# A change to a kernel

A Trainium2 kernel in raw Bass. Each change is traced through the code before it is run; then its result is given, and at the end why.

## The inputs

From the reference program:

~~~python
kernel_name = 'mk_sandwich_d2_jaxref_r8_7d4318'
~~~

The reference program's inputs, by name, type and shape:

~~~text
L0_attn_hidden_states: float32 [4, 256, 512]
L0_attn_W_in: float32 [2048, 512]
L0_attn_conv_w: float32 [1024, 4]
L0_attn_conv_b: float32 [1024]
L0_attn_W_x: float32 [64, 1024]
L0_attn_W_dt: float32 [1024, 32]
L0_attn_b_dt: float32 [1024]
L0_attn_A_log: float32 [1024, 16]
L0_attn_D: float32 [1024]
L0_attn_W_out: float32 [512, 1024]
L0_ffn_gate_w: int32 [1376, 512]
L0_ffn_gate_s: float32 [1376]
L0_ffn_up_w: int32 [1376, 512]
L0_ffn_up_s: float32 [1376]
L0_ffn_down_w: int32 [512, 1376]
L0_ffn_down_s: float32 [512]
L1_attn_Wq: float32 [4096, 512]
L1_attn_Wkr: float32 [512, 512]
L1_attn_Wdk: float32 [512, 512]
L1_attn_Wupk: float32 [512, 512]
L1_attn_Wupv: float32 [1024, 512]
L1_attn_Wo: float32 [512, 4096]
L1_ffn_w1: float32 [1792, 512]
L1_ffn_mean_w1: float32 [1792, 512]
L1_ffn_w2: float32 [512, 1792]
L1_ffn_mean_w2: float32 [512, 1792]
L1_ffn_w3: float32 [1792, 512]
L1_ffn_mean_w3: float32 [1792, 512]
~~~

## The kernel

This version passes the check below. Parts that the changes do not touch are left out, as marked.

~~~python
import numpy as np
import concourse.bass as bass
from concourse import mybir
F32 = mybir.dt.float32
F32R = mybir.dt.float32r
I32 = mybir.dt.int32
ALU = mybir.AluOpType
ACT = mybir.ActivationFunctionType
AX_X = mybir.AxisListType.X
P = 128
BATCH, SEQ, DM = 4, 256, 512
TOK = BATCH * SEQ
TT = TOK // P
KM = DM // P
HALF = 512
D_IN, N_ST, K_CONV, RANK = 1024, 16, 4, 32
KI = D_IN // P
NX = RANK + 2 * N_ST
# ... lines 19 to 21 left out
HEADS, GROUPS, HD = 32, 8, 128
HPG = HEADS // GROUPS
QT = SEQ // P
# ... lines 25 to 38 left out
KB = 1024
class Places:
    def __init__(self, nc, tag, start, end):
        self.nc, self.tag, self.at, self.end = nc, tag, start, end
    def __call__(self, name, shape, dt=F32):
# ... lines 44 to 48 left out
class Stretches:
    def __init__(self, nc, *stretches):
        self.places = [Places(nc, f"stretch{i}", a, b) for i, (a, b) in enumerate(stretches)]
    def __call__(self, name, shape, dt=F32):
        size = int(np.prod(shape[1:])) * 4
        for p in self.places:
            if p.at + size <= p.end:
                return p(name, shape, dt)
        raise ValueError(f"no room for {name}")
# ... lines 58 to 66 left out
def at_least(eng, sem, value):
    if isinstance(value, int) and value <= 0:
        return
    eng.wait_ge(sem, value)
# ... lines 71 to 82 left out
def f32(ap):
    return ap.bitcast(F32)
# ... lines 85 to 88 left out
def load_inputs(nc, M, x_in, consts):
    signals = Signals(nc)
    loaded = signals("inputs_loaded")
    made = signals("small_consts_made")
    with nc.Block() as block:
# ... lines 94 to 101 left out
        @block.gpsimd
        def _(pool):
            nc.gpsimd.memset(M.half[:, :], -0.5).then_inc(made, 1)
            nc.gpsimd.memset(M.ones[:, :], 1.0).then_inc(made, 1)
# ... lines 106 to 112 stand in the diff
    split_w, split_wl = sem("w_hi"), sem("w_lo")
    gated, h_hi, h_lo = sem("hidden_gated"), sem("hidden_hi"), sem("hidden_lo")
    h_first = sem("hidden_first")
    next_in, next_hi, next_lo = sem("next_weights_in"), sem("next_weights_hi"), sem("next_weights_lo")
    y_ready, scaled = sem("y_ready"), sem("y_scaled")
# ... lines 118 to 122 left out
    ahead_in, x_in = sem("ahead_in"), [sem(f"x_in{i}") for i in range(len(x_loads))]
    transposed, x_hi, x_lo, stored = sem("transposed"), sem("x_hi"), sem("x_lo"), sem("stored")
    if proj:
        if halves is None:
            wh, wl = [[place(f"{n}{k}", [P, DM], F32R)[:, :] for k in range(K)] for n in ("wh", "wl")]
        else:
# ... lines 129 to 134 stand in the diff
    xn = [place(f"xn{i}", [P, DM]) for i in range(2)]
    ident = M.const[:, C_ID:C_ID + P]
    ps_y = [M.ps[:, 2 * i + 1, :] for i in range(2)]
# ... lines 138 to 143 stand in the diff
        return ps_y[s]
    def x_of(t):
        return M.x[:, t, :]
    with nc.Block() as block:
        @block.sync
        def _(sp):
            for i, (_, dst, src) in enumerate(x_loads):
                sp.dma_start(dst, src).then_inc(x_in[i], 16)
            for i, (dst, src) in enumerate(ahead):
                sp.dma_start(dst, src).then_inc(next_in if i < len(next_split) else ahead_in, 16)
            for t in range(TT if store else 0):
                sp.wait_ge(x_new, t + 1)
                sp.dma_start(last_out[t * P:(t + 1) * P, :], M.x[:, t, :]).then_inc(stored, 16)
            if store:
                sp.wait_ge(stored, 16 * TT)
            if ahead:
                at_least(sp, next_in, 16 * len(next_split))
                sp.wait_ge(ahead_in, 16 * (len(ahead) - len(next_split)))
        @block.tensor
        def _(pe):
            def next_product(i):
                bank, split, hi, lo = next_products[i]
                pe.wait_ge(next_hi, split + 1)
                pe.wait_ge(next_lo, split + 1)
                at_least(pe, x_lo, TT // 2)
                for k in range(KM):
                    for j, (w, x) in enumerate(((hi, M.xh), (hi, M.xl), (lo, M.xh))):
                        nc.tensor.matmul(M.ps[:, bank, :], w(k), x[:, k, 0:HALF], start=(k == 0 and j == 0),
                                         stop=(k == KM - 1 and j == 2))
            def transposes(t, s):
                at_least(pe, xn_ready, t + 1)
                at_least(pe, x_lo, t - 1)
                for c in range(KM):
# ... lines 177 to 183 stand in the diff
                            pe.wait_ge(h_hi, 1)
                        nc.tensor.matmul(ps_y[s], hh[s][:, k, :], wh[k], start=(k == 0), stop=False)
                    for k in range(K):
                        nc.tensor.matmul(ps_y[s], hh[s][:, k, :], wl[k], start=False, stop=False)
                    pe.wait_ge(h_lo, 1)
                    for k in range(K):
# ... lines 190 to 205 stand in the diff
                if not store and t >= lag:
                    transposes(t - lag, (t - lag) % 2)
            for t in range(TT + (0 if store else lag)):
                step(t, t % 2)
            for i in range(2, len(next_products)):
                next_product(i)
# ... lines 212 to 218 stand in the diff
                    src = hg[s][:, :, :]
                nc.scalar.activation(hh[s][:, :, :], src, ACT.Copy).then_inc(h_hi, 1)
            def x_high(t, s):
                at_least(act, transposed, t + 1)
                nc.scalar.activation(M.xh[:, :, cols(t, P)], ps_t[s].rearrange("p (c q) -> p c q", c=KM), ACT.Copy).then_inc(x_hi, 1)
            def y_norm(t, s):
                act.wait_ge(y_shift, t + 1)
                nc.scalar.activation(ps_y[s], ps_y[s], ACT.Identity, scale=small[:, s, 9:10],
                                     bias=small[:, s, 10:11]).then_inc(y_normed, 1)
            def x_norm(t, s):
                act.wait_ge(x_shift, t + 1)
                at_least(act, transposed, t - 1)
# ... lines 231 to 237 stand in the diff
                if proj and not store and 0 <= t - 1 < TT:
                    x_norm(t - 1, 1 - s)
                if proj and t < TT:
                    y_norm(t, s)
                if 0 <= t - 2 < len(next_split):
# ... lines 243 to 249 stand in the diff
                hidden_hi(0, 0)
                for k in range(K):
                    nc.scalar.activation(wh[k], w_raw[:, k, :], ACT.Copy).then_inc(split_w, 1)
# ... lines 253 to 255 left out
        def _(pool):
            def gating(t, s):
                if gate is not None and t < TT:
                    at_least(pool, h_lo, t - 1)
                    nc.gpsimd.tensor_tensor(hg[s][:, :, :], hidden(t, s), gate(t, s),
# ... lines 261 to 268 stand in the diff
                nc.gpsimd.tensor_tensor(small[:, s, out:out + 1], small[:, s, col:col + 1], M.half[:, :],
                                        ALU.pow).then_inc(done, 1)
            to_new = 0 if proj or norm_only else 1
            def step(t, s):
                if not norm_only and t < TT:
                    rstd(y_var, y_rstd, 9, t, s, 8)
                if proj and t + 2 < TT:
                    hidden_low(t + 2, s)
                if not store and 0 <= t - to_new < TT:
# ... lines 278 to 284 stand in the diff
                    hidden_low(0, 0)
                else:
                    pool.wait_ge(h_lo, 1)
# ... lines 288 to 292 left out
        def _(dve):
            def x_norm(t, s):
                at_least(dve, x_rstd, t + 1)
                at_least(dve, transposed, t - 1)
                nc.vector.tensor_scalar(xn[s][:, :], x_of(t), small[:, s, 22:23], small[:, s, 25:26],
                                        ALU.subtract, ALU.mult).then_inc(xn_ready, 1)
            def x_low(t, s):
                dve.wait_ge(x_hi, t + 1)
                nc.vector.tensor_tensor(M.xl[:, :, cols(t, P)], ps_t[s].rearrange("p (c q) -> p c q", c=KM),
# ... lines 302 to 308 stand in the diff
                    at_least(dve, scaled, t + 1)
                nc.vector.bn_stats(small[:, s, 0:6], y).then_inc(y_stats, 1)
                at_least(dve, y_stats, t + 1)
# ... lines 312 to 324 left out
            def add_y(t, s):
                at_least(dve, y_normed, t + 1)
                nc.vector.tensor_tensor(x_of(t), ps_y[s], x_of(t), ALU.add).then_inc(x_new, 1)
            def residual(t, s):
                at_least(dve, y_rstd, t + 1)
                at_least(dve, x_new, t)
                nc.vector.tensor_scalar(tmp[:, :], y_of(t, s), small[:, s, 6:7], small[:, s, 9:10],
                                        ALU.subtract, ALU.mult).then_inc(y_normed, 1)
# ... lines 333 to 348 left out
            def step_proj(t):
# ... lines 350 to 360 left out
                if 0 <= t - 3 < len(next_split):
                    raw, hi, lo = next_split[t - 3]
                    dve.wait_ge(next_hi, t - 2)
                    nc.vector.tensor_tensor(lo, raw, f32(hi), ALU.subtract).then_inc(next_lo, 1)
            def step(t):
                if not norm_only and t < TT:
                    y_moments_of(t, t % 2)
                if not (store or norm_only) and 0 <= t - to_norm < TT:
                    x_norm(t - to_norm, (t - to_norm) % 2)
                if 0 <= t - to_new < TT:
                    if not norm_only:
                        residual(t - to_new, (t - to_new) % 2)
                    if not store:
                        x_moments_of(t - to_new, (t - to_new) % 2)
                if norm_only and 0 <= t - to_norm < TT:
# ... lines 376 to 382 stand in the diff
                for k in range(K):
                    dve.wait_ge(split_w, k + 1)
                    nc.vector.tensor_tensor(wl[k], w_raw[:, k, :], f32(wh[k]), ALU.subtract).then_inc(split_wl, 1)
            for t in range(TT + max(to_norm, to_low)):
                if proj:
# ... lines 388 to 391 left out
def widen_phase(nc, tag, M, place, F, kind, raw_dram, base_dram=None, hidden=None,
                x_conv=None, gate=None, scales=None, coeff=None, second=None, diff=None, raw=None, base=None, ahead=(), next_w=None, begun=None):
    signals = Signals(nc)
    sem = lambda n: signals(f"{tag}_{n}")
# ... lines 396 to 402 left out
    WC = 2 * KM * P
    RC = WC + DM if kind == "diff" else WC
    done = 0 if begun is None else 2
    if begun is None:
        wh = [place(f"wh{i}", [P, 2, KM, P], F32R) for i in range(2)]
        wl = [place(f"wl{i}", [P, 2, KM, P], F32R) for i in range(2)]
    else:
        wh, wl = begun
# ... lines 411 to 415 left out
        at, held = place.at, F * DM * 4
# ... lines 417 to 419 left out
        place.at = at + held
# ... lines 421 to 423 left out
        M.next_halves = [next_wh[:, k, :] for k in range(F)], [next_wl[:, k, :] for k in range(F)]
        M.next_range = at, at + held
# ... lines 426 to 430 left out
    ps = [[M.ps[:, 4 * s + 2 * a:4 * s + 2 * a + 2, :].rearrange("p a c -> p (a c)") for a in range(2)] for s in range(2)]
    with nc.Block() as block:
        @block.sync
        def _(sp):
# ... lines 435 to 450 left out
            for dst, src in ahead:
                sp.dma_start(dst, src).then_inc(ahead_in, 16)
            if ahead:
                sp.wait_ge(ahead_in, 16 * len(ahead))
# ... lines 455 to 475 left out
        def _(act):
            def prepare(f, s):
                if kind == "diff":
# ... lines 479 to 481 left out
                    src = full[s][:, 0:WC]
                else:
                    at_least(act, raw_in[s], (f - s) * 8)
                    src = raw[s][:, 0:WC]
# ... lines 486 to 497 left out
            def step(f, s):
# ... lines 499 to 504 left out
                if kind == "ssm":
                    at_least(act, prod, 2 * f + 1)
                    at_least(act, first_done, f - 1)
                    nc.scalar.activation(mid[s][:, :], ps[s][0], ACT.Identity, bias=M.vec[:, bass.ds(f + V_CB, 1)],
                                         scale=M.vec[:, bass.ds(f * K_CONV + V_CW + K_CONV - 1, 1)]).then_inc(tap, 1)
# ... lines 510 to 515 left out
                else:
# ... lines 517 to 520 left out
                    nc.scalar.activation(m[:, :], ps[s][0], ACT.Silu, scale=sc).then_inc(first_done, 1)
# ... lines 522 to 532 left out
        def _(pool):
            def lows(f, s):
# ... lines 535 to 537 left out
                src = full[s][:, 0:WC] if kind == "diff" else raw[s][:, 0:WC]
                nc.gpsimd.tensor_tensor(flat(wl[s]), src, f32(flat(wh[s])), ALU.subtract).then_inc(w_lo, 1)
            def difference(f, s):
                at_least(pool, raw_in[s], (f - s) * 16)
                at_least(pool, w_lo, f - 1)
                nc.gpsimd.tensor_tensor(full[s][:, :], raw[s][:, :], base[s][:, :], ALU.subtract).then_inc(w_diff, 1)
            def step(f, s):
# ... lines 545 to 548 left out
                if diff is not None and exists(f, N_SUMS):
                    at_least(pool, d_in[s], (f - s) * 48 + 96)
                    for a in range(3):
                        nc.gpsimd.tensor_tensor(dw[s][:, a, :], dw[s][:, a, :], dm[s][:, a, :], ALU.subtract).then_inc(d_sub, 1)
# ... lines 553 to 558 left out
        def _(dve):
            def int_lows(f, s):
                at_least(dve, w_hi, f + 1 - done)
                nc.vector.tensor_tensor(flat(wl[s]), raw[s][:, :], f32(flat(wh[s])), ALU.subtract).then_inc(w_lo, 1)
            def next_lows(f):
                for k in rows_at[f]:
                    dve.wait_ge(next_hi, k + 1)
                    nc.vector.tensor_tensor(next_wl[:, k, :], next_raw[:, k, :], f32(next_wh[:, k, :]), ALU.subtract).then_inc(next_lo, 1)
            def whole(f, s):
                at_least(dve, w_sign, f + 1)
                for a, lo, hi in ((0, 0, WC // 2), (1, WC // 2, WC), (2, WC, RC)):
                    src = full[s][:, lo:hi]
# ... lines 571 to 573 left out
            def step(f, s):
# ... lines 575 to 580 left out
                if kind == "ssm":
                    m = mid[s][:, :].rearrange("p (b t) -> p b t", b=BATCH)
                    src = ps[s][0].rearrange("p (b t) -> p b t", b=BATCH)
# ... lines 584 to 588 left out
                else:
# ... lines 590 to 592 left out
                    nc.vector.scalar_tensor_tensor(hidden[:, bass.ds(f, 1), :].rearrange("p a c -> p (a c)"), ps[s][1],
# ... lines 594 to 596 left out
                    if done and diff is not None and isinstance(f, int) and f >= 7:
# ... lines 598 to 601 left out
                int_lows(0, 0)
            paired_steps(dve, F, step, tail=tail)
            if kind != "ssm":
                dve.wait_ge(second_done, F)
# ... lines 606 to 612 stand in the diff
    NT = NC * PAIRS
    OWN_AT = (1, 4)
    BANK, DECAY = (0, 1, 2, 3, 0, 4, 2, 3, 1, 4, 0, 3, 2, 4), (0, 1, 2, 0, 1, 2, 0, 1, 2, 3, 0, 1, 2, 3)
    CW = NC * SEQ
# ... lines 617 to 622 stand in the diff
    inflow_pool, inflow_pe, decayed, scanned = sem("inflow_pool"), sem("inflow_pe"), sem("decayed"), sem("scanned")
    decayed_first, y_copied, y_back = sem("decayed_first"), sem("y_copied"), sem("y_back")
    weighted, weighted_pool = sem("weighted"), sem("weighted_pool")
    summed, summed_pool, finished, skip_ready = sem("summed"), sem("summed_pool"), sem("finished"), sem("skip_ready")
    gated = sem("gated")
# ... lines 628 to 648 left out
    halves = [slice(h * HALF, (h + 1) * HALF) for h in range(2)]
# ... lines 650 to 659 left out
    ps_y = M.ps[:, 7, 0:SEQ]
# ... lines 661 to 674 left out
    def scans_by(s, p):
        return s * (PAIRS + 1) + p + 2
# ... lines 677 to 686 left out
    with nc.Block() as block:
        @block.sync
        def _(sp):
            def rows(b, dst, n, k):
                return dst, bc_dram[b:b + 1, n:n + k, :].broadcast_to((P, k, SEQ))
            def load(b):
                sp.wait_ge(inflow_pool, b * KI)
                sp.dma_start(*rows(b, bm[:, :, :], 0, NC)).then_inc(b_in, 16)
                for h in range(SLOTS):
                    sp.wait_ge(weighted_pool, b * KI * SLOTS - 2 + h)
                    sp.dma_start(*rows(b, cm[:, 4 * h:4 * h + 4, :], N_ST + 4 * h, 4)).then_inc(c_in[h], 16)
                    if h < OWN:
                        sp.wait_ge(weighted, b * KI * OWN - 1 + h)
                        n = 4 * SLOTS + NC * h
                        sp.dma_start(*rows(b, cm[:, n:n + NC, :], N_ST + n, NC)).then_inc(c_own_in[h], 16)
            sp.wait_ge(normed, 2)
            for b in range(BATCH):
                sp.dma_start(bc_dram[b, :, :], ssm[RANK:NX, b * SEQ:(b + 1) * SEQ]).then_inc(stored, 16)
            sp.wait_ge(stored, 16 * BATCH)
            sp.dma_start(bm[:, :, :], bc_dram[0:1, 0:NC, :].broadcast_to((P, NC, SEQ))).then_inc(bm_in, 16)
# ... lines 707 to 715 stand in the diff
            def drive(s, r):
                at_least(pool, u_flipped, s - 1)
                nc.gpsimd.tensor_tensor(u[r], flat_dt[:, cols(s, SEQ)], flat_x[:, cols(s, SEQ)], ALU.mult).then_inc(u_ready, 1)
            def inflow(s, r, b):
                at_least(pool, b_in, b * 16)
                at_least(pool, summed_pool, (s - 2) * SLOTS + 1)
                pool.wait_ge(u_ready, s + 1)
                nc.gpsimd.tensor_tensor(by_state(half_slot(r, 0)), bm[:, :, :],
                                        u[r].rearrange("p (a t) -> p a t", a=1).broadcast_to((P, NC, SEQ)),
                                        ALU.mult).then_inc(inflow_pool, 1)
            def gating(s):
                pool.wait_ge(finished, s + 1)
                nc.gpsimd.tensor_tensor(flat_x[:, cols(s, SEQ)], flat_x[:, cols(s, SEQ)], flat_gate[:, cols(s, SEQ)],
                                        ALU.mult).then_inc(gated, 1)
            def weigh(s, r, h, b):
# ... lines 731 to 734 left out
                pool.wait_ge(scanned, scans_by(s, (0, 3, 6)[h]))
                nc.gpsimd.tensor_tensor(slot[h][r], slot[h][r], weights(4 * h, 4), ALU.mult).then_inc(weighted_pool, 1)
# ... lines 737 to 766 left out
            pool.wait_ge(gated, TILES)
        @block.scalar
        def _(act):
            def keep(s):
                act.wait_ge(summed_pool, (s + 1) * SLOTS)
                at_least(act, y_back, s)
                nc.scalar.activation(y_kept, ps_y, ACT.Copy).then_inc(y_copied, 1)
            def finish(s):
                act.wait_ge(y_back, s + 1)
                nc.scalar.activation(flat_x[:, cols(s, SEQ)], ps_back, ACT.Copy).then_inc(finished, 1)
            def turn(s, r):
                act.wait_ge(u_flipped, s + 1)
                nc.scalar.activation(ut[r], ps_u, ACT.Copy).then_inc(u_turned, 1)
            def skip(s, r):
                nc.scalar.activation(xd[r], flat_x[:, cols(s, SEQ)], ACT.Identity,
                                     scale=M.vec[:, bass.ds(s + V_D, 1)]).then_inc(skip_ready, 1)
            def decays(s, bank, first, signal):
                for n in range(NC):
                    ins = nc.scalar.activation(by_state(bank)[:, n, 1:SEQ], flat_dt[:, bass.ds(s * SEQ + 1, SEQ - 1)], ACT.Exp,
                                               scale=M.vec[:, bass.ds(s * N_ST + V_AL + first + n, 1)])
                ins.then_inc(signal, 1)
            def decay_start(s):
                at_least(act, scanned, scans_by(s - 1, -1))
                decays(s, decay_first, 0, decayed_first)
            def decay_pair(s, r, p):
                at_least(act, scanned, scans_by(*last_use(DECAY, s, r, p)))
                decays(s, decay_of(r, p), STATES_OF[p], decayed)
            def diagonals(b, p):
                if not isinstance(p, int) or p < PAIRS:
                    at_least(act, inflow_pe, (b - 1) * KI * PAIRS)
                    for t in range(QT):
                        for n in range(NC):
# ... lines 799 to 804 stand in the diff
                    first = isinstance(s, int) and s == 0
                    last = final(b, r, switch)
                    decay_pair(s, r, 3)
# ... lines 808 to 815 left out
                        finish(s - 1)
                    if not last:
                        decay_start(s + 1)
# ... lines 819 to 824 stand in the diff
            def magnitude(i):
                h, f = i // KI, i % KI
                act.wait_ge(pre, i + 1)
# ... lines 828 to 836 left out
            def root(h):
                act.wait_ge(eps_added, h + 1)
                nc.scalar.activation(sq[:, halves[h]], sq[:, halves[h]], ACT.Sqrt).then_inc(rooted, 1)
            nc.scalar.activation(M.vec[:, V_AL:V_D], M.vec[:, V_AL:V_D], ACT.Exp).then_inc(a_exp, 1)
            for h in range(2):
                act.wait_ge(raw_ready, h + 1)
                nc.scalar.activation(sq[:, halves[h]], ps_x[:, halves[h]], ACT.Square).then_inc(squared, 1)
                nc.scalar.activation(raw[:, halves[h]], ps_x[:, halves[h]], ACT.Copy).then_inc(kept, 1)
# ... lines 845 to 851 left out
            for i in range(KI, PIECES):
                if i == KI + 2:
                    act.wait_ge(b_flipped, 1)
                    nc.scalar.activation(b_turned[:, :].rearrange("p (i n) -> p i n", n=NT), ps_b[:, :, B_OWN:B_OWN + NT],
                                         ACT.Copy).then_inc(b_kept, 1)
# ... lines 857 to 861 left out
            for i, f in enumerate(LOG_ORDER):
# ... lines 863 to 868 left out
            turn(0, 0)
            act.wait_ge(dt_done, KI)
            decay_start(0)
# ... lines 872 to 877 stand in the diff
        def _(dve):
            def recur_first(s, r):
                dve.wait_ge(inflow_pool, s + 1)
                dve.wait_ge(decayed_first, s + 1)
                nc.vector.tensor_tensor_scan(half_slot(r, 0), decay_first, half_slot(r, 0), 0.0, ALU.mult, ALU.add).then_inc(scanned, 1)
            def recur(s, r, p):
                dve.wait_ge(inflow_pe, s * PAIRS + p + 1)
                dve.wait_ge(decayed, s * PAIRS + p + 1)
                out = state_of(r, p)
                if p in slot_of:
                    h = slot_of[p] // 2
                    at_least(dve, summed_pool, (s - (2 if h == 0 else 1)) * SLOTS + h + 1)
                    out = half_slot(r, slot_of[p])
                nc.vector.tensor_tensor_scan(out, decay_of(r, p), state_of(r, p), 0.0, ALU.mult, ALU.add).then_inc(scanned, 1)
# ... lines 892 to 894 left out
            def weigh(s, r, i):
                dve.wait_ge(scanned, scans_by(s, OWN_AT[i]))
                nc.vector.tensor_tensor(own[i], state_of(r, OWN_AT[i]), weights(4 * SLOTS + NC * i, NC), ALU.mult).then_inc(weighted, 1)
# ... lines 898 to 920 left out
            def mean_eps(h):
                dve.wait_ge(mean_ready, h + 1)
                nc.vector.tensor_scalar(sq[:, halves[h]], ps_m[:, halves[h]], RMS_EPS, None, ALU.add).then_inc(eps_added, 1)
            def normalise(h):
                dve.wait_ge(rooted, h + 1)
                nc.vector.reciprocal(sq[:, halves[h]], sq[:, halves[h]]).then_inc(inverse, 1)
                dve.wait_ge(inverse, h + 1)
                dve.wait_ge(kept, h + 1)
                nc.vector.tensor_tensor(ssm[0:NX, halves[h]], raw[:, halves[h]], sq[:, halves[h]], ALU.mult).then_inc(normed, 1)
# ... lines 930 to 940 left out
            for i, f in enumerate(LOG_ORDER):
# ... lines 942 to 944 left out
            dve.wait_ge(dt_done, KI)
            dve.wait_ge(cm_in, 16)
            for d in [decay_first] + decay:
# ... lines 948 to 953 stand in the diff
                pe.wait_ge(u_ready, s + 1)
                at_least(pe, u_turned, s)
                at_least(pe, finished, s - 2)
                for t in range(QT):
                    mm = nc.tensor.transpose(ps_u[:, t * P:(t + 1) * P], u[r][:, t * P:(t + 1) * P], ident)
                mm.then_inc(u_flipped, 1)
            def inflow(s, r, p, b):
                if p == 0:
                    at_least(pe, diag_made, b * PAIRS)
# ... lines 963 to 981 left out
            def slot_sums(s, r, h):
                pe.wait_ge(weighted_pool, s * SLOTS + h + 1)
# ... lines 984 to 991 left out
            def back(s):
                pe.wait_ge(y_copied, s + 1)
                at_least(pe, finished, s)
                pe.wait_ge(u_turned, min(s + 3, TILES) if isinstance(s, int) else s + 3)
# ... lines 996 to 1025 left out
            def mean(h):
                pe.wait_ge(squared, h + 1)
                nc.tensor.matmul(ps_m[:, halves[h]], block_mean[:, :], sq[:, halves[h]], start=True, stop=True).then_inc(mean_ready, 1)
# ... lines 1029 to 1037 left out
            for i in range(PIECES):
# ... lines 1039 to 1049 left out
                nc.tensor.matmul(ps_dt[i % 4], wdt[:, f * P:(f + 1) * P], ssm[:, halves[h]], start=True, stop=True).then_inc(pre, 1)
            pe.wait_ge(b_kept, 1)
            flip(0, 0)
            pe.wait_ge(diag_first, QT)
            inflow(0, 0, 0, 0)
# ... lines 1055 to 1064 stand in the diff
    sem = lambda n: signals(f"kv_{n}")
    R = ROPE_HALF
    NF, VC = 3 * KM, GROUPS * HD
    BUFS = 4
# ... lines 1069 to 1072 left out
    RING = 3
# ... lines 1074 to 1081 left out
    split = len(items) - RING
# ... lines 1083 to 1085 left out
    ps = [M.ps[:, 2 * s:2 * s + 2, :].rearrange("p a c -> p (a c)") for s in range(BUFS)]
# ... lines 1087 to 1092 left out
    with nc.Block() as block:
        @block.sync
        def _(sp):
            for it, (kind, i) in enumerate(items):
# ... lines 1097 to 1099 left out
                src, dst = (w_kv[:, i * KM * P:(i + 1) * KM * P], raw[it % RING][:, 0:KM * P]) if kind == "step" else (w_v[:, i, :], raw[it % RING][:, :])
                sp.dma_start(dst, src).then_inc(raw_in[it % RING], 16)
            sp.wait_ge(w_lo, split)
# ... lines 1103 to 1106 left out
        def _(pe):
# ... lines 1108 to 1123 left out
            nc.tensor.matmul(M.ps[:, 7, 0:3], M.ones[:, :], M.row_sums[:, :], start=True, stop=True).then_inc(total, 1)
# ... lines 1125 to 1139 left out
            pe.wait_ge(w_lo, split)
# ... lines 1141 to 1151 left out
        def _(act):
            def high(it):
# ... lines 1154 to 1157 left out
                src, hi, _ = weight(it)
                nc.scalar.activation(hi, src, ACT.Copy).then_inc(w_hi, 1)
            def evacuate(f):
                act.wait_ge(prod, f + 1)
                src = ps[f % BUFS]
                if f >= NF:
                    if f == NF + TT // 2:
                        act.wait_ge(rotated, 4 * KM)
                    nc.scalar.activation(V[:, f - NF, :], src, ACT.Copy).then_inc(v_kept, 1)
                elif kinds[f] == "latent":
                    nc.scalar.activation(ch[:, f, :], src, ACT.Copy).then_inc(c_hi, 1)
# ... lines 1169 to 1188 left out
        def _(pool):
            def low(it):
                pool.wait_ge(w_hi, it - RING + 1)
                src, hi, lo = weight(it)
# ... lines 1193 to 1207 left out
        def _(dve):
# ... lines 1209 to 1218 left out
            for f in range(NF):
                src = ps[f % BUFS]
# ... lines 1221 to 1236 left out
def attention_mlp_phase(nc, M, place, raw, wqh, wql, K, V, acc, wq, wo, w_mlp, b_mlp, hidden, down, mid,
                        mw_raw, mw_base, mwh, mwl, xn, down_halves):
    signals = Signals(nc)
    sem = lambda n: signals(f"att_{n}")
# ... lines 1241 to 1258 left out
    prod, gated, kept = sem("mlp_products"), sem("mlp_gated"), sem("mlp_hidden_kept")
# ... lines 1260 to 1262 left out
    WC = 2 * KM * P
# ... lines 1264 to 1306 left out
    with nc.Block() as block:
# ... lines 1308 to 1482 left out
        def _(act):
# ... lines 1484 to 1547 left out
            def gate(f):
# ... lines 1549 to 1875 left out
def program(nc, D, out, stop_after=None, taps=None):
    M = type("Memory", (), {})()
    M.ps = nc.alloc_psum_tensor("psum", [P, 8, HALF], F32)
    base = (nc.sbuf_base + 31) // 32 * 32
    end = nc.sbuf_usable_end // 32 * 32
    resident = Places(nc, "res", base, base + 6 * KB)
    M.const = resident("const", [P, C_END])
    M.ones = resident("ones", [P, P])
    M.half = resident("half", [P, 1])
    M.diff_sums = resident("diff_sums", [P, 3, N_SUMS])
    M.row_sums = resident("row_sums", [P, 3])
    M.coeff = resident("coeff", [P, 3])
    z = resident.at
    at = lambda tag, kb: Places(nc, tag, z + kb * KB, end)
    M.x = at("tok", 0)("x", [P, TT, DM])
    opnd = at("opnd", 16)
    M.xh, M.xl = opnd("xh", [P, KM, TOK], F32R), opnd("xl", [P, KM, TOK], F32R)
    M.scratch32 = at("scratch", 16)("s", [P, 8 * TOK])
    mamba = at("ssm", 48)
    x_conv = mamba("x_conv", [P, BATCH, KI * SEQ])
    gate = mamba("gate", [P, BATCH, KI * SEQ])
    dt = mamba("dt", [P, BATCH, KI * SEQ])
    M.vec = mamba("vec", [P, V_END])
    free = (mamba.at - z + KB - 1) // KB
    par = at("par", free)
    wx, wdt, block_mean = par("wx", [P, KI, NX]), par("wdt", [P, D_IN]), par("block_mean", [NX, NX])
    ssm_in = at("in", free + 8)
    in_raw = [ssm_in(f"raw{i}", [P, 2 * KM * P]) for i in range(2)]
    w_res = at("w_out", 116)("w", [P, KI, DM])
    scan_places = at("scan", free + 19)
    bm, cm = scan_places("bm", [P, 2, SEQ]), scan_places("cm", [P, N_ST, SEQ])
    b_turned = scan_places("b_turned", [P, TT * (N_ST - 2)])
    diag = scan_places("diag", [P, QT, N_ST - 2, P]), at("diag_odd", free)("diag", [P, QT, N_ST - 2, P])
    more_decay = [at("decays", free + 15 + 2 * i)(f"decay{i}", [P, HALF]) for i in range(2)]
    top = 190
    gu = at("gu", top)
# ... lines 1912 to 1917 left out
    RC = (2 * KM * P + DM)
    def step_weights(buffers, dram, width):
        return [(b[:, 0:width], dram[:, i * width:(i + 1) * width]) for i, b in enumerate(buffers)]
    load_inputs(nc, M, D["x"], D["const"])
    if stop_after == "load": return M
    tokens = D["x"].rearrange("(t p) c -> p t c", p=P)
    finish_phase(nc, "n0", M, at("n0", free), 0, norm_only=True,
                 x_loads=[(t, M.x[:, t:u, :], tokens[:, t:u, :]) for t, u in ((1, 2), (2, 4), (4, TT))],
                 ahead=step_weights(in_raw, D["w_in"], 2 * KM * P) + [(M.vec[:, :], D["vec"]), (M.const[:, P:], D["const"][:, P:])])
    if stop_after == "n0": return M
    widen_phase(nc, "in", M, ssm_in, KI, "ssm", D["w_in"], x_conv=x_conv, gate=gate, raw=in_raw,
# ... lines 1929 to 1935 stand in the diff
    hidden = mlp("hidden", [P, F0, TOK])
    down_at = mlp.at
    down = mlp("down", [P, F0, DM], I32)
    down_low = Places(nc, "down_low", down_at, mlp.at)("wl", [P, F0, DM], F32R)
    scale_row = mlp("down_s", [P, DM])
    mlp0 = mlp.at
# ... lines 1942 to 1949 stand in the diff
                 ahead=step_weights(gu_raw, D["w_gu"], 2 * KM * P) + [(sc[0][:, :], D["gate_s"]), (sc[1][:, :], D["up_s"]),
                                                                        (down[:, :, :], D["w_down"]),
                                                                        (scale_row[:, :], D["down_s"].broadcast_to((P, DM)))])
    if stop_after == "fa": return M
    widen_phase(nc, "mi", M, Places(nc, "mi", mlp0, z + (top - 16) * KB), F0, "int", D["w_gu"], hidden=hidden, scales=sc, raw=gu_raw,
                next_w=(down, down_low), begun=(mi_wh, mi_wl),
                diff=dict(pairs=[(D["dw1"], D["dm1"]), (D["dw3"], D["dm3"]), (D["dw2"], D["dm2"])], sums=M.diff_sums))
# ... lines 1957 to 1959 left out
    kv_wh, kv_wl = [[kv_w(f"{n}{i}", [P, KM * P], F32R) for i in range(3)] for n in ("wh", "wl")]
    block = lambda w: (lambda k: w[:, k * P:(k + 1) * P])
    finish_phase(nc, "fb", M, Stretches(nc, (mlp0, halves_from), (halves_to, z + 176 * KB)), F0, hidden=plain(hidden),
                 halves=M.next_halves, out_scale=scale_row,
                 next_split=[(kv_raw[i][:, 0:KM * P], kv_wh[i][:, :], kv_wl[i][:, :]) for i in range(3)],
                 next_products=[(2 * i, i, block(kv_wh[i]), block(kv_wl[i])) for i in range(3)],
                 ahead=step_weights(kv_raw, D["w_kv"], KM * P))
# ... lines 1967 to 1969 left out
    K, V = att("k", [P, GROUPS, TOK]), att("v", [P, TT, GROUPS * HD])
    M.K, M.V, M.ch = K, V, ch
# ... lines 1972 to 1975 left out
    place = Stretches(nc, (z + 64 * KB, z + 80 * KB), (z + 144 * KB, z + 176 * KB), (query.at, end))
# ... lines 1977 to 2048 left out
def kernel(**inputs):
# ... lines 2050 to 2053 left out
    D = {n: nc.dram_tensor(f"in_{n}", v.shape, mybir.dt.from_np(v.dtype), kind="ExternalInput").ap() for n, v in arrays.items()}
    D["bc"] = nc.dram_tensor("bc_rows", (BATCH, 2 * N_ST, SEQ), F32).ap()
# ... lines 2056 to 2059 left out
~~~

## The check

Each version is built for the chip and then run in the instruction-level simulator with its race detector on. The run must end, and the outputs must be finite and agree with the reference within bounds. A version can fail by a data race, a semaphore race, a deadlock, NaN or inf, wrong values, a read of memory that it has not written, or a refusal by the build. The simulator fills memory that was never written with NaN and refuses most reads of bytes that still belong to an earlier tile.

## Change 1, to the kernel above

~~~diff
--- before.py
+++ after.py
@@ -106,7 +106,7 @@
             pool.wait_ge(made, 2)
     signals.close()
 def finish_phase(nc, tag, M, place, K, hidden=None, gate=None, w_raw=None, acc=None,
-                 out_scale=None, last_out=None, norm_only=False, ahead=(), x_loads=(), halves=None, next_split=(), next_products=()):
+                 out_scale=None, last_out=None, norm_only=False, ahead=(), x_loads=(), halves=None, begun=None, next_split=(), next_products=()):
     signals = Signals(nc)
     sem = lambda n: signals(f"{tag}_{n}")
     proj = hidden is not None
@@ -129,6 +129,8 @@
             wh, wl = halves
         hh = [place(f"hh{i}", [P, K, P], F32R) for i in range(2)]
         hl = [place(f"hl{i}", [P, K, P], F32R) for i in range(2)]
+        hh_of = lambda t: hh[t % 2] if begun is None or t != 1 else begun[0]
+        hl_of = lambda t: hl[t % 2] if begun is None or t != 1 else begun[1]
         hg = [place(f"hg{i}", [P, K, P]) for i in range(2)] if gate is not None else None
     small = place("small", [P, 2, 32])
     tmp = place("tmp", [P, DM])
@@ -138,6 +140,7 @@
     ps_t = [M.ps[:, 2 * i + 5, :] for i in range(2)]
     store = last_out is not None
     lag = 1 if norm_only else 2
+    made, split = (0, 0) if begun is None else (1, 2)
     def y_of(t, s):
         if not proj:
             return acc[:, bass.ds(t, 1), :].rearrange("p a c -> p (a c)")
@@ -177,7 +180,9 @@
                     mm = nc.tensor.transpose(ps_t[s][:, c * P:(c + 1) * P], xn[s][:, c * P:(c + 1) * P], ident)
                 mm.then_inc(transposed, 1)
             def step(t, s):
-                if proj and t == 0 and halves is not None:
+                if t < made:
+                    pass
+                elif proj and t == 0 and halves is not None:
                     pe.wait_ge(h_first, 1)
                     for k in range(K):
                         if k == K // 2:
@@ -190,16 +195,16 @@
                         mm = nc.tensor.matmul(ps_y[s], hl[s][:, k, :], wh[k], start=False, stop=(k == K - 1))
                     mm.then_inc(y_ready, 1)
                 elif proj and t < TT:
-                    at_least(pe, h_hi, t + 1)
-                    at_least(pe, h_lo, t + 1)
+                    at_least(pe, h_hi, t + 1 - split)
+                    at_least(pe, h_lo, t + 1 - split)
                     at_least(pe, x_new, t - 1)
                     for k in range(K):
-                        if isinstance(t, int) and t == 0:
+                        if t == 0:
                             pe.wait_ge(split_w, k + 1)
                             pe.wait_ge(split_wl, k + 1)
-                        nc.tensor.matmul(ps_y[s], hh[s][:, k, :], wh[k], start=(k == 0), stop=False)
-                        nc.tensor.matmul(ps_y[s], hh[s][:, k, :], wl[k], start=False, stop=False)
-                        mm = nc.tensor.matmul(ps_y[s], hl[s][:, k, :], wh[k], start=False, stop=(k == K - 1))
+                        nc.tensor.matmul(ps_y[s], hh_of(t)[:, k, :], wh[k], start=(k == 0), stop=False)
+                        nc.tensor.matmul(ps_y[s], hh_of(t)[:, k, :], wl[k], start=False, stop=False)
+                        mm = nc.tensor.matmul(ps_y[s], hl_of(t)[:, k, :], wh[k], start=False, stop=(k == K - 1))
                     mm.then_inc(y_ready, 1)
                 if next_products and TT <= t < TT + 2:
                     next_product(t - TT)
@@ -212,7 +217,7 @@
         @block.scalar
         def _(act):
             def hidden_hi(t, s):
-                at_least(act, y_ready, t - 1)
+                at_least(act, y_ready, t - 1 - made)
                 src = hidden(t, s)
                 if gate is not None:
                     at_least(act, gated, t + 1)
@@ -231,7 +236,7 @@
                 nc.scalar.activation(xn[s][:, :], x_of(t), ACT.Identity, scale=small[:, s, 25:26],
                                      bias=small[:, s, 26:27]).then_inc(xn_ready, 1)
             def step(t, s):
-                if proj and t + 1 < TT:
+                if proj and (split + 1 if split else 0) <= t + 1 < TT:
                     hidden_hi(t + 1, 1 - s)
                 if not store and t > lag:
                     x_high(t - lag - 1, (t - lag - 1) % 2)
@@ -243,7 +248,9 @@
                     raw, hi, _ = next_split[t - 2]
                     act.wait_ge(next_in, 16 * len(next_split))
                     nc.scalar.activation(hi, raw, ACT.Copy).then_inc(next_hi, 1)
-            if proj and halves is not None:
+            if split:
+                hidden_hi(2, 0)
+            elif proj and halves is not None:
                 nc.scalar.activation(hh[0][:, 0:K // 2, :], hidden(0, 0)[:, 0:K // 2, :], ACT.Copy).then_inc(h_first, 1)
                 nc.scalar.activation(hh[0][:, K // 2:K, :], hidden(0, 0)[:, K // 2:K, :], ACT.Copy).then_inc(h_hi, 1)
             elif proj:
@@ -261,8 +268,8 @@
                                             ALU.mult).then_inc(gated, 1)
             def hidden_low(t, s):
                 src = hidden(t, s) if gate is None else hg[s][:, :, :]
-                at_least(pool, y_ready, t - 1)
-                at_least(pool, h_hi, t + 1)
+                at_least(pool, y_ready, t - 1 - made)
+                at_least(pool, h_hi, t + 1 - split)
                 nc.gpsimd.tensor_tensor(hl[s][:, :, :], src, f32(hh[s][:, :, :]), ALU.subtract).then_inc(h_lo, 1)
             def rstd(var, done, out, t, s, col):
                 at_least(pool, var, t + 1)
@@ -278,7 +285,7 @@
                     rstd(x_var, x_rstd, 25, t - to_new, (t - to_new) % 2, 24)
                 if proj:
                     gating(t + 3, 1 - s)
-            if proj:
+            if proj and not split:
                 gating(0, 0)
                 gating(1, 1)
                 if halves is None:
@@ -302,7 +309,7 @@
                                         f32(M.xh[:, :, cols(t, P)]), ALU.subtract).then_inc(x_lo, 1)
             def y_moments_of(t, s):
                 if proj:
-                    at_least(dve, y_ready, t + 1)
+                    at_least(dve, y_ready, t + 1 - made)
                 y = y_of(t, s)
                 if out_scale is not None:
                     nc.vector.tensor_tensor(y, ps_y[s], out_scale[:, :], ALU.mult).then_inc(scaled, 1)
@@ -376,7 +383,9 @@
                     x_norm(t - to_norm, (t - to_norm) % 2)
                 if not store and 0 <= t - to_low < TT:
                     x_low(t - to_low, (t - to_low) % 2)
-            if proj and halves is not None:
+            if split:
+                pass
+            elif proj and halves is not None:
                 dve.wait_ge(h_hi, 1)
                 nc.vector.tensor_tensor(hl[0][:, :, :], hidden(0, 0), f32(hh[0][:, :, :]), ALU.subtract).then_inc(h_lo, 1)
             elif proj:
@@ -606,7 +615,7 @@
             if diff is not None:
                 dve.wait_ge(next_lo, F)
     signals.close()
-def scan_phase(nc, M, place, par, x_conv, gate, dt, bc_dram, bm, cm, b_turned, diag, more_decay, w_next, w_next_dram, wx, wdt, block_mean):
+def scan_phase(nc, M, place, par, x_conv, gate, dt, bc_dram, bm, cm, b_turned, diag, more_decay, w_next, w_next_dram, out_high, out_wl, out_hidden, wx, wdt, block_mean):
     signals = Signals(nc)
     sem = lambda n: signals(f"scan_{n}")
     NC, PAIRS, SLOTS, OWN = 2, 7, 3, 2
@@ -617,6 +626,13 @@
     HW = 2 * CW
     TILES = BATCH * KI
     w_in = sem("next_weight_in")
+    out_hi, out_lo, token_hi, token_lo = sem("out_weight_hi"), sem("out_weight_lo"), sem("token_hi"), sem("token_lo")
+    out_multiplied = sem("out_multiplied")
+    EARLY_OUT = KI - 2
+    out_early, out_late = out_high
+    out_wh = [out_early[:, k, :] for k in range(EARLY_OUT)] + [out_late[:, k, :] for k in range(KI - EARLY_OUT)]
+    token_tile = lambda t: x_conv[:, t // QT, :].rearrange("p (d c) -> p d c", d=KI)[:, :, (t % QT) * P:(t % QT + 1) * P]
+    ps_out = M.ps[:, 1, :]
     b_in, c_in = sem("b_in"), [sem(f"c_in{h}") for h in range(SLOTS)]
     c_own_in = [sem(f"c_own_in{i}") for i in range(OWN)]
     heads_zero, u_ready, u_flipped, u_turned = sem("heads_zero"), sem("u_ready"), sem("u_flipped"), sem("u_turned")
@@ -707,9 +723,10 @@
             sp.dma_start(cm[:, :, :], bc_dram[0:1, N_ST:2 * N_ST, :].broadcast_to((P, N_ST, SEQ))).then_inc(cm_in, 16)
             for b in range(1, BATCH):
                 load(b)
-            sp.wait_ge(scanned, (BATCH - 1) * KI * (PAIRS + 1))
-            sp.wait_ge(u_ready, (BATCH - 1) * KI + 1)
-            sp.dma_start(w_next[:, :, :], w_next_dram).then_inc(w_in, 16)
+                if b == BATCH - 2:
+                    sp.wait_ge(scanned, (b * KI + KI // 2) * (PAIRS + 1))
+                    sp.wait_ge(u_ready, b * KI + KI // 2 + 1)
+                    sp.dma_start(w_next[:, :, :], w_next_dram).then_inc(w_in, 16)
             sp.wait_ge(w_in, 16)
         @block.gpsimd
         def _(pool):
@@ -799,6 +816,13 @@
                             ins = nc.scalar.activation(diag[b % 2][:, t, bass.ds(p * NC + n, 1), :].rearrange("p a q -> p (a q)"), ident,
                                                        ACT.Identity, scale=b_turned[:, bass.ds((b * QT + t) * NT + p * NC + n, 1)])
                     ins.then_inc(diag_made, 1)
+            def out_weight(j, r):
+                act.wait_ge(w_in, 16)
+                if isinstance(j, int):
+                    src, out = w_next[:, j * 2 + r, :], out_late[:, r, :]
+                else:
+                    src, out = [w[:, bass.ds(j * 2 + r, 1), :].rearrange("p a c -> p (a c)") for w in (w_next, out_early)]
+                nc.scalar.activation(out, src, ACT.Copy).then_inc(out_hi, 1)
             def body(b, j, switch):
                 for r in range(2):
                     s = b * KI + j * 2 + r
@@ -819,6 +843,8 @@
                         skip(s + 1, 1 - r)
                     if b < BATCH - 1:
                         diagonals(b + 1, j * 2 + r)
+                    else:
+                        out_weight(j, r)
                     if not last:
                         for p in range(3):
                             decay_pair(s + 1, 1 - r, p)
@@ -872,6 +898,8 @@
             for p in range(3):
                 decay_pair(0, 0, p)
             pairs(act, body)
+            act.wait_ge(gated, KI)
+            nc.scalar.activation(out_hidden[0][:, :, :], token_tile(1), ACT.Copy).then_inc(token_hi, 1)
             keep(TILES - 1)
             finish(TILES - 1)
         @block.vector
@@ -948,6 +976,15 @@
                 nc.vector.memset(by_state(d)[:, :, 0:1], 0.0).then_inc(heads_zero, 1)
             dve.wait_ge(heads_zero, 5)
             pairs(dve, body)
+            dve.wait_ge(weighted_pool, TILES * SLOTS)
+            for k in range(KI):
+                dve.wait_ge(out_hi, k + 1)
+                dve.wait_ge(out_multiplied, k + 1)
+                nc.vector.tensor_tensor(out_wl[k], w_next[:, k, :], f32(out_wh[k]), ALU.subtract).then_inc(out_lo, 1)
+            dve.wait_ge(token_hi, 1)
+            nc.vector.tensor_tensor(out_hidden[1][:, :, :], token_tile(1), f32(out_hidden[0][:, :, :]), ALU.subtract).then_inc(token_lo, 1)
+            dve.wait_ge(token_lo, 1)
+            dve.wait_ge(out_lo, KI)
         @block.tensor
         def _(pe):
             def flip(s, r):
@@ -1055,10 +1092,20 @@
             inflow(0, 0, 1, 0)
             pe.wait_ge(dt_done, KI)
             inflow(0, 0, 2, 0)
+            def first_product(k):
+                nc.tensor.matmul(ps_out, token_tile(0)[:, k, :], w_next[:, k, :], start=(k == 0), stop=(k == KI - 1)).then_inc(out_multiplied, 1)
             pairs(pe, body)
             own_sums(TILES - 1, 1)
+            pe.wait_ge(scanned, scans_by(TILES - 1, -1))
+            pe.wait_ge(gated, KI)
+            pe.wait_ge(w_in, 16)
+            for k in range(3):
+                first_product(k)
             slot_sums(TILES - 1, 1, 2)
+            first_product(3)
             back(TILES - 1)
+            for k in range(4, KI):
+                first_product(k)
     signals.close()
 def key_value_phase(nc, M, place, spare, raw, wh, wl, K, V, ch, cl, w_kv, w_v, wq_raw, wqh, wql, wq):
     signals = Signals(nc)
@@ -1929,7 +1976,12 @@
                 ahead=[(wx[:, :, :], D["w_x"]), (wdt[:, :], D["w_dt"]), (block_mean[:, :], D["block_mean"])])
     M.x_conv, M.gate, M.dt = x_conv, gate, dt
     if stop_after == "in": return M
-    scan_phase(nc, M, scan_places, par, x_conv, gate, dt, D["bc"], bm, cm, b_turned, diag, more_decay, w_res, D["w_out"], wx, wdt, block_mean)
+    out_high = at("out_high", 80)("wh", [P, KI - 2, DM], F32R), at("out_high_end", 132)("wh", [P, 2, DM], F32R)
+    out_low = at("out_low", 116)("wl", [P, KI, DM], F32R)
+    out_halves = [w[:, k, :] for w in out_high for k in range(w.shape[1])], [out_low[:, k, :] for k in range(KI)]
+    out_hidden = [at("out_tokens", 182 + 4 * i)(n, [P, KI, P], F32R) for i, n in enumerate(("hh", "hl"))]
+    scan_phase(nc, M, scan_places, par, x_conv, gate, dt, D["bc"], bm, cm, b_turned, diag, more_decay, w_res, D["w_out"],
+               out_high, out_halves[1], out_hidden, wx, wdt, block_mean)
     if stop_after == "scan": return M
     tile_of = lambda a: (lambda t, s: a[:, t // QT, :].rearrange("p (d c) -> p d c", d=KI)[:, :, s * P:(s + 1) * P])
     mlp = at("mlp0", 48)
@@ -1942,8 +1994,8 @@
     wide = at("mi_w", top - 16)
     mi_wh, mi_wl = [[wide(f"{n}{i}", [P, 2, KM, P], F32R) for i in range(2)] for n in ("wh", "wl")]
     part = lambda w, a: (lambda k: w[:, a, k, :])
-    finish_phase(nc, "fa", M, Stretches(nc, (z + 80 * KB, down_at), (z + 132 * KB, z + (top - 16) * KB), (gu.at, end)), KI,
-                 hidden=tile_of(x_conv), w_raw=w_res,
+    finish_phase(nc, "fa", M, Stretches(nc, (z + 136 * KB, z + (top - 16) * KB)), KI,
+                 hidden=tile_of(x_conv), halves=out_halves, begun=out_hidden,
                  next_split=[(gu_raw[i][:, 0:2 * KM * P],) + tuple(w[i][:, :, :, :].rearrange("p a k o -> p (a k o)") for w in (mi_wh, mi_wl))
                              for i in range(2)],
                  next_products=[(4 * i + 2 * a, i, part(mi_wh[i], a), part(mi_wl[i], a)) for i in range(2) for a in range(2)],
~~~

### Trace

1. The hunks in the diff's order.
- `finish_phase` gains `begun`; `hh_of`/`hl_of` give tile 1's halves; `made, split = (1, 2)`.
- PE, ACT, Pool and DVE counts shift by `made` or `split`: `y_ready`, `h_hi`, `h_lo`; ACT begins at `hidden_hi(2, 0)`.
- `scan_phase` gains `out_high`, `out_wl`, `out_hidden`, five semaphores, and `ps_out` = PSUM bank 1.
- The `w_next` DMA moves ahead, to b = 2.
- ACT gains `out_weight` and a copy of `token_tile(1)`; DVE gains eight subtractions and the token's low half; PE gains `first_product`.
- `program` places `out_high` at 80 and 132 KB, `out_low` at 116 KB, `out_hidden` at 182 and 186 KB; "fa" gets the stretch 136 to 174 KB.

2. Counts in `finish_phase`. PE skips t=0. At t=1 the waits are `h_hi >= 0` and `h_lo >= 0`, both skipped, with operands from `begun`. At t=2 it wants 1 and 1: `hidden_hi(2, 0)` is ACT's first and `hidden_low(2, 0)` Pool's first, which waits `h_hi >= 1`. At t=7 it wants 6, and tiles 2 to 7 make six. `y_moments_of(0)` wants `y_ready >= 0`, and bank 1 is `ps_y[0]`; t=1 wants 1, t=7 wants 7, and seven increments exist. ACT's step 0 has t+1=1 < 3, so it does nothing; step 1 is also skipped (2 < 3); step 2 makes tile 3. Reuse of `hh[0]` by tile 4 wants `y_ready >= 2`, which is tiles 1 and 2. The counts hold.

3. Space in "fa". K=8: four halves of 4 KB, `tmp` 2 KB, two `xn` of 2 KB and `small` 256 B make about 22 KB in 38 KB. Tile 1's halves at 182 to 190 lie where `mi_wl` is (top-16 = 174, after two 4 KB `mi_wh`). DVE writes `lo` at t=3, after its `y_ready >= 1` for tile 1, so PE has read them by then.

4. The early DMA. `x_conv` is 48 to 80 KB, `gate` 80 to 112, `dt` 112 to 144, at 1 KB a tile. `w_res` covers 116 to 132, which is `dt` tiles 4 to 19. The DMA waits `scanned >= (2*8+4)*8` = 160, all scans through tile 19, hence their decays, and `u_ready >= 21`, hence `drive` through tile 20. The bytes are free.

5. `out_weight` in b=3. The split of 6 and 2 needs j=0..2 as loop values and j=3 as an integer. The guard `p < PAIRS` in `diagonals` likewise needs the final p=7 as an integer. `pairs` itself is left out. `out_early`, 80 to 92, covers gates 0 to 11; ACT has `w_in`, behind `u_ready >= 21`, and gating of those tiles should stand earlier on Pool, though Pool's body is left out. `out_late`, 132 to 136, is `dt` tiles 20 to 23, long consumed at s=30.

6. In-place low weights. `out_wl[k]` shares `w_next[k]`'s address exactly. DVE waits `out_hi >= k+1` (ACT has read it) and `out_multiplied >= k+1` (PE has read it). Can this stall? PE's products 0 to 2 need `gated >= 8` and `w_in`, both early. Product 3 follows `slot_sums`, which needs `weighted_pool`; Pool needs scans issued before DVE's tail. No cycle is seen.

7. Bank 1. `BANK` gives bank 1 to p=1 for both parities. For s=31, `scanned >= 249` covers only the first scan. Is p=1's state still read by DVE then? `own_sums(TILES-1, 1)` precedes on PE and should need the second weighing, which follows `weigh(31, r, 0)` on DVE; its body is left out. Bank 1's last reader is then done. `start` clears bits only in bank 1 (the Trainium skill's page on PSUM), while the sums stand in bank 7.

8. Token halves, source: `token_tile(1)` is batch 0, columns 128 to 255, and `gated >= 8` covers tiles 0 to 7. Destination: what lies at 182 to 190 KB during the scan? `vec` follows `dt` at 144 KB. `decays` indexes `s * N_ST + V_AL` and `skip` indexes `s + V_D` with s from 0 to 31, the same s that indexes `flat_dt`. So `vec` has at least 512 + 32 columns, plus 32 taps and 8 biases: 584 × 4 = 2336 bytes. That passes 146 KB, so `free` is at least 147.

9. With `free` = 147, `scan_places` starts at 166: `bm` 166 to 168, `cm` 168 to 184, `b_turned` to about 184.4, `diag[0]` to about 198.4. `out_hidden[0]`, 182 to 186, covers `cm` rows 14 and 15, `b_turned`, and part of `diag[0]`. The last two are idle: b=3 uses `diag[1]`, and ACT's earlier reads of `b_turned` are ordered before its write through `diag_made`, `inflow_pe` and ACT's own waits for `scanned`. Rows 14 and 15 are the weights of the second own pair: n = 4\*3 + 2\*1 = 14 in `load`, and `weights(4 * SLOTS + NC * i, NC)` with i=1 in DVE's `weigh`.

10. Is DVE's last read of rows 14 and 15 ordered before ACT's write? `weigh(31, 1, 1)` waits `scanned >= scans_by(31, 4)` = 254 and increments `weighted` to 64. ACT's write is preceded by `act.wait_ge(gated, KI)`, met since batch 1. ACT's other late waits: `decay_pair(31, 1, 6)` uses decay buffer 3, last used by p=2, so `scanned >= 252`; `finish(30)` waits `y_back >= 31`, a matter of tile 30. The printed waits `w_in`, `gated` and `summed_pool` for tile 30 say nothing of `weighted` 64. `keep(31)`, which waits `summed_pool`, stands after the copy. At 252, scans p=3 and p=4 and the weighing may all be ahead. Nothing printed orders ACT's write after DVE's read.

11. Would a larger `free` help? At 148 `cm` ends at 185 and rows 13 to 15 are hit; only 145 or less would clear it, which step 8 excludes. The second half, 186 to 190, written by DVE itself, touches only `diag[0]`.

12. Weighing. The counts, the in-place weights and bank 1 close, with some lines unseen. The open fault is ACT's copy into `out_hidden[0]` against DVE's read of `cm` rows 14 and 15 for tile 31. The two engines run freely there, so a race report is expected before any comparison of values. The uncertainty is in `vec`'s exact size and ACT's left-out lines.

Verdict before the run: it fails with a data race (chance of passing: 27 in 100).

### Result

The version failed with a data race.

~~~text
RaceCondition: Single-core race (core 0)
READ(scan_cm_70) without proper synchronization with prior op WRITE(out_tokens_hh_993) which is Activation instruction #814, but this READ is only synchronized with Activation instructions through #809.
Prior Instruction I-3938 : ACT Activation wait:S[scan_gated]>=8 out=[dt.float32r@out_tokens_hh_993_set:[[1024, 128], [1, 1024]]] in=[dt.float32@ssm_x_conv_59_set+128:[[8192, 128], [256, 8], [1, 128]], 0, 1, 0] func=ActivationFunctionType.Copy  update:S[scan_token_hi]++1
Current Instruction I-5043 : DVE TensorTensor wait:S[scan_scanned]>=254 out=[dt.float32@scratch_s_58_set+4608:[[8192, 128], [1, 512]]] in=[dt.float32@psum_set+2560:[[4096, 128], [1, 512]], dt.float32@scan_cm_70_set+3584:[[4096, 128], [1, 512]]] op=AluOpType.mult  update:S[scan_weighted]++1
~~~

## Trying a fix

Step 10 found this fault: the Activation write of `out_tokens_hh` waits only for `scan_gated` >= 8, while DVE's read at `scan_cm` element 3584, row 14, waits for `scan_scanned` >= 254. ACT must wait for `weighted` to reach 32 * 2 = 64, which no later weighing follows.

~~~diff
--- before.py
+++ after.py
@@ -900,4 +900,5 @@
             pairs(act, body)
             act.wait_ge(gated, KI)
+            act.wait_ge(weighted, TILES * OWN)
             nc.scalar.activation(out_hidden[0][:, :, :], token_tile(1), ACT.Copy).then_inc(token_hi, 1)
             keep(TILES - 1)
~~~

DVE increments `weighted` twice a tile, so 64 places the copy after the last own weighing. Those weighings need neither `keep(31)` nor `finish(31)`, which follow the copy on ACT, so no cycle is seen. The remaining risk is a second fault in PSUM bank 1 or in the halves handed to "fa", where some lines are left out; the counts in steps 2 to 6 hold, which weighs for a pass. Chance of passing: 82 in 100.

The patched version passed the check.

The run confirms that 64 is reachable without a deadlock and orders the copy after both own weighings; it was not run on a chip. The wait cures the fault and keeps the buffer and the early products. It gives up the copy's freedom to run beside the last weighing, and `keep(TILES - 1)` queues behind it. That DVE weighs twice a tile rests on its left-out body, though `load`'s counts agree.

## Why change 1 failed

Engines run independently, and unsynced access to one memory is a real hazard, by the Trainium skill's overview. The copy's wait for `gated` makes its source ready and says nothing of DVE's last read of the destination's bytes. Before the change, no scan-phase instruction wrote hidden halves over these rows. On a chip the weighing could multiply by token data instead of the C rows.

The trace in hindsight. The forecast was right. Steps 8 to 10 decided it; the 252 in step 10 is an inference that the message does not show. Step 7 is false in "`BANK` gives bank 1 to p=1": `BANK` entries are not PSUM bank numbers. The message's read for tile 31, p=4, is entry 3 (index 7+4 = 11), at +2560, which is bank 5. Entry 1's bank is not printed. Step 2's "so it does nothing" is too wide: in ACT's steps 0 and 1 the new guard skips only `hidden_hi`, while the printed `if proj and t < TT:` still runs `y_norm`. Step 5's Pool order, step 6's freedom from stalls and step 7's own sums rested on left-out lines. The patched version runs those lines unchanged and passed.

To carry over. When a change places a buffer by fixed address inside a phase, work out which live buffers hold those bytes and check that the new writer is ordered, directly or through other waits, after their last access, the final trip's included.
